# A change to a kernel

A Trainium2 kernel in raw Bass. Each change is traced through the code before it is run; then its result is given, and at the end why.

## The inputs

The reference program's inputs, by name, type and shape:

~~~text
x: float32 [6250, 256]
src: int32 [106250]
dst: int32 [106250]
L0_gnn_Wq1: float32 [64, 256]
L0_gnn_bq1: float32 [64]
L0_gnn_Wk1: float32 [64, 256]
L0_gnn_bk1: float32 [64]
L0_gnn_Wv1: float32 [64, 256]
L0_gnn_bv1: float32 [64]
L0_gnn_Ws1: float32 [64, 256]
L0_gnn_bs1: float32 [64]
L0_gnn_Wq2: float32 [64, 64]
L0_gnn_bq2: float32 [64]
L0_gnn_Wk2: float32 [64, 64]
L0_gnn_bk2: float32 [64]
L0_gnn_Wv2: float32 [64, 64]
L0_gnn_bv2: float32 [64]
L0_gnn_Ws2: float32 [64, 64]
L0_gnn_bs2: float32 [64]
L0_gnn_Wo: float32 [256, 64]
L0_gnn_bo: float32 [256]
L0_ffn_Wr: float32 [256, 8]
L0_ffn_br: float32 [8]
L0_ffn_W1: float32 [8, 256, 256]
L0_ffn_b1: float32 [8, 256]
L0_ffn_g1: float32 [8, 256]
L0_ffn_be1: float32 [8, 256]
L0_ffn_m1: float32 [8, 256]
L0_ffn_v1: float32 [8, 256]
L0_ffn_W2: float32 [8, 256, 256]
L0_ffn_b2: float32 [8, 256]
L0_ffn_g2: float32 [8, 256]
L0_ffn_be2: float32 [8, 256]
L0_ffn_m2: float32 [8, 256]
L0_ffn_v2: float32 [8, 256]
L0_ffn_Wo: float32 [8, 256, 256]
L0_ffn_bo: float32 [8, 256]
~~~

## The kernel

This version passes the check below. Parts that the changes do not touch are left out, as marked.

~~~python
from contextlib import ExitStack
import numpy as np
import concourse.bass as bass
from concourse import mybir
F32 = mybir.dt.float32
F32R = mybir.dt.float32r
BF16 = mybir.dt.bfloat16
I32 = mybir.dt.int32
ALU = mybir.AluOpType
ACT = mybir.ActivationFunctionType
AX = mybir.AxisListType
ts = bass.ts
P = 128
N, E, D = 6250, 106250, 256
HEADS, CH = 4, 16
HC = HEADS * CH
EXPERTS, HID = 8, 256
EXPERT_LAYERS = ("W1", "W2", "Wo")
KC = D // P
LN_EPS, BN_EPS, DEN_EPS = 1e-5, 1e-3, 1e-16
NT = -(-N // P)
NP = NT * P
GROUP = 7
NG = NT // GROUP
assert NG * GROUP == NT and NG % 2 == 1
STREAMS = 2
STEP = 512
TPB = STEP // P
UNROLL = 4
BLOCKS = -(-E // (STREAMS * STEP * UNROLL)) * UNROLL
STEPS = BLOCKS // UNROLL
EARLY = 1
HALF = BLOCKS * STEP
EP = STREAMS * HALF
ROW = HC + 2 * HEADS
DEN, MAX = HC, HC + HEADS
SCOLS = 128
SROWS = -(-E // SCOLS)
NEG = -3.0e38
SKIP = float(1 << 22)
Q0, K0, S0 = 0, HC, 3 * HC
PROJ = 4 * HC
HTOK = GROUP * P // 2
GTOK = GROUP * P
assert STEPS - 2 == len(EXPERT_LAYERS) * EXPERTS
def each_group(eng, body):
    body(0)
    with eng.Fori(1, NG) as g:
# ... lines 49 to 52 left out
class Steps:
    def __init__(self, eng, done, at=0):
        self.eng, self.done, self.at = eng, done, at
    def __call__(self, instruction):
        self.at = self.at + 1
        instruction.then_inc(self.done, 1)
        self.eng.wait_ge(self.done, self.at)
def build(nc, d):
    kv_t = nc.dram_tensor("kv_table", [NP, 2 * HC], F32, kind="Internal").ap()
    q_t = nc.dram_tensor("q_table", [NP, HC], F32, kind="Internal").ap()
    qz_t = nc.dram_tensor("q_at_starts", [EP, HC], F32, kind="Internal").ap()
    sum_t = nc.dram_tensor("running_sums", [EP, ROW], F32, kind="Internal").ap()
    mask_t = nc.dram_tensor("masks", [STREAMS, BLOCKS, 2 * STEP], BF16, kind="Internal").ap()
    qz_blocks = qz_t.rearrange("(b j p s) c -> b p j (s c)", j=TPB, p=P, s=STREAMS)
    sum_blocks = sum_t.rearrange("(b j p s) c -> b p j (s c)", j=TPB, p=P, s=STREAMS)
    kv_nodes = kv_t.rearrange("(i p) c -> p i c", p=P)
    q_nodes = q_t.rearrange("(i p) c -> p i c", p=P)
    with ExitStack() as whole:
        def keep(name, shape, dt=F32):
            return whole.enter_context(nc.sbuf_tensor(name, shape, dt))
# ... lines 73 to 76 left out
        start_row = keep("start_row", [P, NT], I32)
        end_row = keep("end_row", [P, NT], I32)
        span_bias = keep("span_bias", [P, NT])
        present = keep("present", [P, NT])
        cut_ix = keep("cut_ix", [16, 1], I32)
        cut_q = keep("cut_q", [16, HC])
        eps = keep("eps", [P, 1])
        skip = keep("skip", [P, NT, HC])
        edges = whole.enter_context(ExitStack())
        ix = edges.enter_context(nc.sbuf_tensor("ix", [P, BLOCKS, TPB * STREAMS], I32, side="right"))
        ix_in = whole.enter_context(nc.semaphore("ix_in"))
        kv_in = [whole.enter_context(nc.semaphore(f"kv_in{u}")) for u in range(UNROLL)]
        kv = edges.enter_context(nc.sbuf_tensor("kv", [P, UNROLL, TPB, STREAMS * 2 * HC], F32, side="right"))
        proj = first.enter_context(nc.sbuf_tensor("proj", [P, NT, PROJ], F32))
        def scatter_q(pool, done, g):
            for i in range(GROUP * g, GROUP * (g + 1)):
                pool.indirect_dma_start(qz_t, bass.IndirectOffsetOnAxis(start_row[:, i:i + 1], 0),
                                        proj[:, i, Q0:Q0 + HC], None,
                                        bounds_check=EP - 1, oob_is_err=False).then_inc(done, 16)
        def gather_cut(pool, stored, got):
            pool.wait_ge(stored, 16 * 2 * NG)
            pool.indirect_dma_start(cut_q[:, :], None, q_t, bass.IndirectOffsetOnAxis(cut_ix[:, :], 0),
                                    bounds_check=NP - 1, oob_is_err=False).then_inc(got, 16)
        def store_cut(sp, done, got, cut_done):
            sp.wait_ge(got, 16)
            sp.wait_ge(done, 16 * NT)
            sp.dma_start(qz_t[1:2, :], cut_q[0:1, :]).then_inc(cut_done, 16)
            sp.wait_ge(cut_done, 16)
        def gather_block(pool, b):
            for j in range(TPB):
                for s in range(STREAMS):
                    n = STREAMS * j + s
                    pool.indirect_dma_start(kv[:, b % UNROLL, j, 2 * HC * s:2 * HC * (s + 1)], None, kv_t,
                                            bass.IndirectOffsetOnAxis(ix[:, b, n:n + 1], 0)).then_inc(kv_in[b % UNROLL], 16)
# ... lines 111 to 121 stand in the diff
            step(step.eng.tensor_tensor(var, mean, mean, ALU.mult))
            step(step.eng.scalar_tensor_tensor(var, var, D / 4.0, stat[:, :, 2], ALU.mult, ALU.add))
            step(step.eng.tensor_tensor(var, var, stat[:, :, 5], ALU.add))
            step(step.eng.tensor_scalar(var, var, 1.0 / D, None, ALU.mult))
            step(step.eng.tensor_tensor(mean, stat[:, :, 1], stat[:, :, 4], ALU.add))
            step(step.eng.tensor_scalar(mean, mean, 0.5, None, ALU.mult))
        with ExitStack() as phase:
            def sb(name, shape, dt=F32):
                return phase.enter_context(nc.sbuf_tensor(name, shape, dt))
            def pb(name):
# ... lines 132 to 139 stand in the diff
            stat = sb("stat", [P, NT, 6])
            node_i = sb("node_i", [P, NT], I32)
            node = sb("node", [P, NT])
            samples_i = sb("samples_i", [P, SROWS], I32)
            samples = sb("samples", [P, SROWS])
            signs = sb("signs", [P, GROUP, SROWS], BF16)
            below = sb("below", [P, GROUP, SCOLS], BF16)
            half_less = sb("half_less", [P, NT])
            balance = sb("balance", [P, NT])
            found = sb("found", [P, NT])
            chunk_no = sb("chunk_no", [P, NT])
            chunk_ix = sb("chunk_ix", [P, NT], I32)
            chunk = sb("chunk", [P, NT, SCOLS], I32)
            start = sb("start", [P, NT + 1])
# ... lines 154 to 159 stand in the diff
            dst_b = sb("dst_b", [BLOCKS, STREAMS, STEP], I32)
            prev_b = sb("prev_b", [BLOCKS, STREAMS, STEP], I32)
            mask_b = sb("mask_b", [BLOCKS, STREAMS, 2, STEP], BF16)
            w1t = sb("w1t", [P, KC, PROJ])
            b1 = sb("b1", [P, PROJ])
            mean_less = sb("mean_less", [P, NT])
            xh = sb("xh", [P, 2, D])
            xT = sb("xT", [P, 2, KC, P])
            psT = [pb(f"psT{i}") for i in range(2)]
            psP = [pb(f"psP{i}") for i in range(4)]
            psN = pb("psN")
# ... lines 171 to 180 stand in the diff
            xhat_ready, turned, xT_ready, product, projected = (sem(n) for n in (
                "xhat_ready", "turned", "xT_ready", "product", "projected"))
            stored, scattered, cut_got, cut_done = (sem(n) for n in ("stored", "scattered", "cut_got", "cut_done"))
            samples_ready, counted, chunks, normed, row_step = (sem(n) for n in (
                "samples_ready", "counted", "chunks", "normed", "row_step"))
            block = phase.enter_context(nc.Block(no_gpsimd_drain=True))
            @block.sync
            def _(sp):
# ... lines 189 to 191 left out
                sp.dma_start(x_sb[:, :, :], d["x"].rearrange("(i p) c -> p i c", p=P)).then_inc(x_in, 16)
# ... lines 193 to 197 left out
                for m in range(FILLS):
                    if m >= len(filled):
                        sp.wait_ge(filled[m % len(filled)], 16 * (m // len(filled)))
                    if m == 2:
                        sp.wait_ge(masks_made, 1)
# ... lines 203 to 209 stand in the diff
            def _(pool):
                pool.iota(node_i[:, :], pattern=[[P, NT]], base=0, channel_multiplier=1).then_inc(numbered, 1)
                pool.memset(zeros[:, :], 0.0).then_inc(zeroed, 1)
                for m, v in ((identity, 0.0), (shift, 0.0), (wrap, 0.0), (head_sum, CH ** -0.5), (pick, 0.0)):
                    pool.memset(m[:, :], v).then_inc(made, 1)
                pool.wait_ge(made, 5)
                pool.affine_select(out=identity[:, :], in_=identity[:, :], compare_op=ALU.not_equal, fill=1.0,
                                   base=0, pattern=[[-1, P]], channel_multiplier=1).then_inc(constants, 1)
                pool.affine_select(out=shift[:, :], in_=shift[:, :], compare_op=ALU.not_equal, fill=1.0,
                                   base=-1, pattern=[[-1, P]], channel_multiplier=1).then_inc(constants, 1)
                pool.memset(wrap[0:1, P - 1:P], 1.0).then_inc(constants, 1)
                pool.affine_select(out=pick[:, :], in_=pick[:, :], compare_op=ALU.not_equal, fill=1.0,
                                   base=0, pattern=[[-CH, STREAMS * HEADS]], channel_multiplier=1).then_inc(constants, 1)
                blocks = head_sum[:, :].rearrange("p (j c) -> p j c", c=CH)
                pool.affine_select(out=blocks, in_=blocks, compare_op=ALU.is_ge, fill=0.0, base=0,
                                   pattern=[[-CH, P // CH], [0, CH]], channel_multiplier=1).then_inc(made, 1)
# ... lines 226 to 238 stand in the diff
                                                bounds_check=SROWS - 1, oob_is_err=False).then_inc(chunk_in[g], 16)
                for g in range(NG):
# ... lines 241 to 249 stand in the diff
                gather_cut(pool, stored, cut_got)
                pool.wait_ge(ix_in, 16)
                gather_early(pool)
            @block.scalar
            def _(act):
                act.wait_ge(samples_ready, 1)
                def group(g):
                    for u in range(GROUP):
                        t = GROUP * g + u
                        wait_past(act, counted, t - GROUP + 1)
                        act.activation(signs[:, u, :], samples[:, :], ACT.Sign, bias=half_less[:, ts(t, 1)], scale=-1.0,
                                       accum_out=balance[:, ts(t, 1)]).then_inc(counted, 1)
                each_group(act, group)
# ... lines 263 to 266 left out
                def group(g):
                    for k in range(GROUP + 1):
                        if k < GROUP:
                            t = GROUP * g + k
                            wait_past(act, turned, t if k == 0 else t - 1)
                            act.activation(xh[:, k % 2, :], x_sb[:, t, :], ACT.Identity, bias=mean_less[:, ts(t, 1)],
                                           scale=rstd[:, ts(t, 1)]).then_inc(xhat_ready, 1)
                        if k >= 1:
                            u, t = k - 1, GROUP * g + k - 1
                            act.wait_ge(turned, t + 1)
                            wait_past(act, product, t if u == 0 else t - 1)
                            act.activation(xT[:, u % 2, :, :].rearrange("p k n -> p (k n)"), psT[u % 2][:, 0:D],
                                           ACT.Copy).then_inc(xT_ready, 1)
                each_group(act, group)
            @block.tensor
            def _(pe):
                pe.wait_ge(constants, 5)
                pe.wait_ge(w_in, 32)
                def group(g):
                    for k in range(GROUP + 1):
                        if k < GROUP:
                            t = GROUP * g + k
                            pe.wait_ge(xhat_ready, t + 1)
                            pe.wait_ge(xT_ready, t if k == 0 else t - 1)
                            for c in range(KC):
                                ins = pe.transpose(psT[k % 2][:, P * c:P * (c + 1)], xh[:, k % 2, P * c:P * (c + 1)], identity[:, :])
                            ins.then_inc(turned, 1)
                        if k >= 1:
                            u, t = k - 1, GROUP * g + k - 1
                            pe.wait_ge(xT_ready, t + 1)
                            before = 4 if u >= 4 else GROUP - 4 if u < 3 else GROUP
                            wait_past(pe, projected, t - before + 1)
                            for c in range(KC):
                                ins = pe.matmul(psP[u % 4][:, 0:PROJ], xT[:, u % 2, c, :], w1t[:, c, :],
# ... lines 301 to 312 stand in the diff
                dve.memset(eps[:, :], LN_EPS).then_inc(eps_set, 1)
                step = Steps(dve, dve_step)
                dve.wait_ge(numbered, 1)
                step(dve.tensor_copy(node[:, :], node_i[:, :]))
                dve.wait_ge(samples_in, 16)
                step(dve.tensor_copy(samples[:, :], samples_i[:, :]))
                step(dve.tensor_scalar(half_less[:, :], node[:, :], -0.5, None, ALU.add))
                dve.sem_inc(samples_ready, 1)
                dve.wait_ge(edges_in, 32)
                step(dve.tensor_tensor(mask_b[:, :, 0, :], dst_b[:, :, :], prev_b[:, :, :], ALU.is_equal))
# ... lines 323 to 337 stand in the diff
                dve.sem_inc(normed, 1)
                dve.wait_ge(w_in, 32)
                def add_bias(g):
                    for k in range(GROUP):
                        t = GROUP * g + k
                        dve.wait_ge(product, t + 1)
                        dve.tensor_tensor(proj[:, t, :], psP[k % 4][:, 0:PROJ], b1[:, :], ALU.add).then_inc(projected, 1)
                def search(g):
                    of = ts(g, GROUP)
                    step_row = Steps(dve, row_step, 2 * g)
                    dve.wait_ge(chunks, g + 1)
# ... lines 349 to 360 stand in the diff
                dve.wait_ge(shifted, 1)
                step(dve.tensor_copy(nxt[:, :], psN[:, 0:NT]))
                first = start[:, 0:NT]
                step(dve.tensor_tensor(present[:, :], nxt[:, :], first, ALU.is_gt))
                step(dve.tensor_scalar(t0[:, :], first, float(HALF), 1.0 - 2 * HALF, ALU.is_ge, ALU.mult))
                step(dve.scalar_tensor_tensor(t0[:, :], first, 2.0, t0[:, :], ALU.mult, ALU.add))
# ... lines 367 to 379 stand in the diff
        q_in = [edge_sem(f"q_in{u}") for u in range(UNROLL)]
        mask_in = [edge_sem(f"mask_in{u}") for u in range(UNROLL)]
        rows_out = [edge_sem(f"rows_out{i}") for i in range(2)]
        cleared, kq_turned, v_turned, out_turned = (edge_sem(n) for n in ("cleared", "kq_turned", "v_turned", "out_turned"))
        q_held, kq_ready, logits_ready, carried, top_ready = (edge_sem(n) for n in (
            "q_held", "kq_ready", "logits_ready", "carried", "top_ready"))
# ... lines 386 to 388 left out
        def edge_phase(layer):
            with ExitStack() as phase:
                def sb(name, shape, dt=F32):
                    return phase.enter_context(nc.sbuf_tensor(f"{name}_{layer}", shape, dt))
                def pb(name):
                    return phase.enter_context(nc.psum_tensor(f"{name}_{layer}", [P, STEP], F32))
# ... lines 395 to 400 left out
                before = sb("before", [P, STEP])
# ... lines 402 to 417 left out
                def each_step(eng, body):
                    for i in range(past, past + peeled):
                        body(i)
                    with eng.Fori(past + peeled, past + STEPS) as i:
# ... lines 422 to 464 left out
                def _(pe):
                    def turn_kq(b, u, i):
# ... lines 467 to 470 left out
                        for j in range(TPB):
                            pe.transpose(kT[u % 2][:, P * j:P * (j + 1)], kv[:, u, j, 0::2], identity[:, :])
                            ins = pe.transpose(qT[:, P * j:P * (j + 1)], qz[:, u, j, :], identity[:, :])
                        ins.then_inc(kq_turned, 1)
# ... lines 475 to 479 left out
                    def turn_v(b, u, i):
                        wait_past(pe, weighted, b)
                        for j in range(TPB):
                            ins = pe.transpose(vT[:, P * j:P * (j + 1)], kv[:, u, j, 1::2], identity[:, :])
                        ins.then_inc(v_turned, 1)
                    def turn_results(b, u, i):
# ... lines 486 to 488 left out
                        for j in range(TPB):
                            of = slice(P * j, P * (j + 1))
                            pe.transpose(outT[:, of], run_v[:, u, of], identity[:, :])
                            pe.matmul(restT[:, 0, j, :], run_d[:, u, of], pick[:, :], start=True, stop=True)
                            ins = pe.matmul(restT[:, 1, j, :], top[:, u, of], pick[:, :],
                                            start=True, stop=True)
                        ins.then_inc(out_turned, 1)
                    each_block(pe, [turn_kq, logits, turn_v, turn_results])
                @block.vector
                def _(dve):
# ... lines 499 to 503 left out
                    if layer == 1:
                        dve.sem_inc(w_parted, 1)
# ... lines 506 to 509 left out
                    def hold_q(b, u, i):
# ... lines 511 to 514 left out
                        dve.tensor_tensor_scan(held_q[:, h, :], mask[:, u, 0, :], qT[:, :],
                                               held_q[:, 1 - h, STEP - 1:STEP], ALU.mult, ALU.add).then_inc(q_held, 1)
                        dve.wait_ge(q_held, b + 1)
                        wait_past(dve, logits_ready, b - 1)
                        dve.tensor_tensor(kq[:, h, :], kT[h][:, :], held_q[:, h, :], ALU.mult).then_inc(kq_ready, 1)
                    def maximum(b, u, i):
# ... lines 521 to 523 left out
                        dve.tensor_tensor(before[:, 0:1], top[:, (u - 1) % U, STEP - 1:STEP], mask[:, u, 1, 0:1],
                                          ALU.add).then_inc(carried, 1)
                        dve.wait_ge(carried, b + 1)
                        dve.wait_ge(logits_ready, b + 1)
                        dve.tensor_tensor_scan(before[:, 1:STEP], logit[:, 0:STEP - 1], mask[:, u, 1, 1:STEP],
                                               before[:, 0:1], ALU.max, ALU.add).then_inc(grown, 1)
# ... lines 530 to 534 left out
                    def sums(b, u, i):
# ... lines 536 to 538 left out
                        dve.tensor_tensor(wv[:, h, :], vT[:, :], ex[:, h, :], ALU.mult).then_inc(weighted, 1)
                        wait_past(dve, out_turned, b - U + 1)
                        wait_past(dve, d_summed, b)
                        dve.tensor_tensor_scan(run_d[:, u, :], keep_ex[:, :], ex[:, h, :],
                                               run_d[:, (u - 1) % U, STEP - 1:STEP], ALU.mult, ALU.add).then_inc(d_summed, 1)
                        dve.wait_ge(weighted, b + 1)
                        wait_past(dve, v_summed, b)
                        dve.tensor_tensor_scan(run_v[:, u, :], keep_ex[:, :], wv[:, h, :],
                                               run_v[:, (u - 1) % U, STEP - 1:STEP], ALU.mult, ALU.add).then_inc(v_summed, 1)
# ... lines 548 to 584 left out
        class NodeResults:
# ... lines 586 to 596 left out
            def distances(self, dve, step, of, fin):
                step(dve.tensor_tensor(self.mb[:, :, :], span_bias[:, of].unsqueeze(2).to_broadcast(all4),
                                       self.cut[:, MAX:MAX + HEADS].unsqueeze(1).to_broadcast(all4), ALU.add))
# ... lines 600 to 602 left out
            def sum_parts(self, dve, step, of, fin):
                step(dve.tensor_tensor(self.den[:, :, :], fin[:, :, DEN:DEN + HEADS], self.wx[:, :, 0, :], ALU.mult))
                step(dve.tensor_tensor(self.part[:, :, :], self.cut[:, DEN:DEN + HEADS].unsqueeze(1).to_broadcast(all4),
                                       self.wx[:, :, 1, :], ALU.mult))
                step(dve.scalar_tensor_tensor(self.den[:, :, :].rearrange("p i h -> p (i h)"), self.den[:, :, :].rearrange("p i h -> p (i h)"),
                                              DEN_EPS, self.part[:, :, :].rearrange("p i h -> p (i h)"), ALU.add, ALU.add))
                step(dve.reciprocal(self.den[:, :, :], self.den[:, :, :]))
                step(dve.tensor_tensor(self.den[:, :, :], self.den[:, :, :], present[:, of].unsqueeze(2).to_broadcast(all4), ALU.mult))
                step(dve.tensor_tensor(self.wx[:, :, :, :], self.wx[:, :, :, :], self.den[:, :, :].unsqueeze(2).to_broadcast([P, GROUP, 2, HEADS]), ALU.mult))
                step(dve.tensor_tensor(by_head(self.h[:, :, :]), by_head(fin[:, :, 0:HC]),
                                       self.wx[:, :, 0, :].unsqueeze(3).to_broadcast(all64), ALU.mult))
                step(dve.tensor_tensor(by_head(self.ov[:, :, :]), self.wx[:, :, 1, :].unsqueeze(3).to_broadcast(all64),
                                       self.cut[:, 0:HC].rearrange("p (h c) -> p h c", c=CH).unsqueeze(1).to_broadcast(all64), ALU.mult))
            def finish(self, dve, step, skip_path):
                step(dve.tensor_tensor(self.h[:, :, :], self.h[:, :, :], self.ov[:, :, :], ALU.add))
                step(dve.tensor_tensor(self.ov[:, :, :], self.h[:, :, :], skip_path, ALU.add))
# ... lines 619 to 622 left out
        def node_phase():
            with ExitStack() as phase:
                def sb(name, shape, dt=F32):
                    return phase.enter_context(nc.sbuf_tensor(f"{name}_n", shape, dt))
                def pb(name):
                    return phase.enter_context(nc.psum_tensor(f"{name}_n", [P, 512], F32))
                def sem(name):
                    return whole.enter_context(nc.semaphore(f"{name}_n"))
                G = GROUP
                AHEAD = 3
                fin = sb("fin", [P, NT, ROW])
# ... lines 634 to 638 left out
                fin_in = [sem(f"fin_in{g}") for g in range(NG)]
                w_in, cut_in, fins, weights_wanted, weights_ready, comb = (sem(n) for n in (
                    "w_in", "cut_in", "fins", "weights_wanted", "weights_ready", "comb"))
                ones, combined, turned, hT_ready, product, projected, skipped = (sem(n) for n in (
                    "ones", "combined", "turned", "hT_ready", "product", "projected", "skipped"))
                stored, scattered, cut_got, cut_done = (sem(n) for n in ("stored", "scattered", "cut_got", "cut_done"))
                block = phase.enter_context(nc.Block(no_gpsimd_drain=True))
                QUADS = (slice(0, 4), slice(4, G))
                def pair(n):
                    return slice(2 * n, min(2 * n + 2, G))
# ... lines 649 to 651 left out
                def _(sp):
                    sp.dma_start(res.cut[:, :], sum_t[2 * (HALF - 1)].partition_broadcast(P)).then_inc(cut_in, 16)
                    sp.dma_start(w_sb[:, :], d["proj2"]).then_inc(w_in, 16)
                    store_tables(sp, projected, 4, stored)
                    store_cut(sp, scattered, cut_got, cut_done)
                @block.gpsimd
                def _(pool):
# ... lines 659 to 663 left out
                    def announce(g):
                        pool.wait_ge(fin_in[g], 16 * G)
                        pool.sem_inc(fins, 1)
# ... lines 667 to 670 left out
                    for g in range(NG):
                        if g + AHEAD < NG:
                            gather(g + AHEAD)
                        if g + AHEAD - 1 < NG:
                            announce(g + AHEAD - 1)
                        pool.wait_ge(projected, 4 * (g + 1))
                        scatter_q(pool, scattered, g)
                    gather_cut(pool, stored, cut_got)
                    gather_early(pool)
                @block.tensor
                def _(pe):
                    pe.wait_ge(w_in, 16)
                    pe.wait_ge(ones, 1)
                    def group(g):
                        pe.wait_ge(combined, g + 1)
                        for n, tiles in enumerate(QUADS):
                            for k, u in enumerate(range(tiles.start, tiles.stop)):
                                ins = pe.matmul(psT[n][0:HC, P * k:P * (k + 1)], res.h[:, u, :], identity[:, :],
                                                start=True, stop=True)
                            ins.then_inc(turned, 1)
                        pe.wait_ge(hT_ready, 2 * g + 2)
                        for n in range(4):
                            wait_past(pe, skipped, 4 * g + n - 3)
                            for k, u in enumerate(range(pair(n).start, pair(n).stop)):
                                ins = pe.matmul(psP[n][:, PROJ * k:PROJ * (k + 1)], hT[:, P * u:P * (u + 1)], w_sb[:, :],
                                                start=True, stop=True)
                            ins.then_inc(product, 1)
                    each_group(pe, group)
                @block.scalar
                def _(act):
# ... lines 701 to 708 left out
                    def take_skip(g):
                        for n in range(4):
                            act.wait_ge(projected, 4 * g + n + 1)
                            tiles = bass.ds(G * g + pair(n).start, pair(n).stop - pair(n).start)
                            act.activation(skip[:, tiles, :], by_tile(psP[n], n)[:, :, S0:PROJ], ACT.Copy).then_inc(skipped, 1)
# ... lines 714 to 721 left out
                def _(dve):
# ... lines 723 to 725 left out
                    def combine(g):
# ... lines 727 to 730 left out
                        dve.sem_inc(weights_wanted, 1)
# ... lines 732 to 734 left out
                        res.finish(dve, step, proj[:, of, S0:PROJ]).then_inc(combined, 1)
                    def take_projections(g):
                        for n in range(4):
                            dve.wait_ge(product, 4 * g + n + 1)
                            tiles = bass.ds(G * g + pair(n).start, pair(n).stop - pair(n).start)
                            dve.tensor_copy(proj[:, tiles, 0:S0], by_tile(psP[n], n)[:, :, 0:S0]).then_inc(projected, 1)
# ... lines 741 to 745 left out
        def expert_phase():
            with ExitStack() as phase:
                def sb(name, shape, dt=F32):
                    return phase.enter_context(nc.sbuf_tensor(f"{name}_x", shape, dt))
                def pb(name):
                    return phase.enter_context(nc.psum_tensor(f"{name}_x", [P, 512], F32))
                def sem(name):
                    return whole.enter_context(nc.semaphore(f"{name}_x"))
                G = GROUP
# ... lines 755 to 764 left out
                stat = sb("stat", [P, G, 6])
# ... lines 766 to 790 left out
                consts_in, bn_in, bn_eps_set, bn_rooted, bn_step, folded, wr_split = (sem(n) for n in (
                    "consts_in", "bn_in", "bn_eps_set", "bn_rooted", "bn_step", "folded", "wr_split"))
                fin_in, x_in, combined, weights_wanted, weights_ready, comb = (sem(n) for n in (
                    "fin_in", "x_in", "combined", "weights_wanted", "weights_ready", "comb"))
                residual, stats_done, aggregated, rooted, norm, y_ready, y_high = (sem(n) for n in (
                    "residual", "stats_done", "aggregated", "rooted", "norm", "y_ready", "y_high"))
                smax, gap_ready, exp_ready, gate_ready, bias_added = (sem(n) for n in (
                    "smax", "gap_ready", "exp_ready", "gate_ready", "bias_added"))
                ones, stacked, stack_in = sem("ones"), sem("stacked"), sem("stack_in")
                in_bank, bank_read = sem("in_bank"), [sem(f"bank_read{i}") for i in range(2)]
                formed, relued, parted, out_formed, added, stored = (sem(n) for n in (
# ... lines 802 to 804 left out
                TURN_H, PROJECT, TURN_Y = 0, 2, 6
                ROUTE, TURN_GATE, BIAS = 10, 11, 13
# ... lines 807 to 837 left out
                def _(sp):
                    sp.sem_inc(stored, 16)
# ... lines 840 to 852 left out
                    with sp.Fori(0, NG) as g:
                        sp.wait_ge(added, FREE_ADDED + OUTS * (g + 1))
                        sp.dma_start(d["out"].rearrange("(i p) c -> p i c", p=P)[:, ts(g, G), :],
                                     total[:, :, :]).then_inc(stored, 16)
                    sp.wait_ge(stored, 16 * (NG + 1))
                @block.gpsimd
                def _(pool):
# ... lines 860 to 870 left out
                    pool.wait_ge(x_in, 16 * NG)
                @block.tensor
                def _(pe):
                    pe.sem_inc(out_formed, FREE_OUT)
                    pe.wait_ge(consts_in, 16 * CONSTS)
                    def before(p):
                        def turn_h():
                            pe.wait_ge(combined, p + 1)
                            for n, tiles in enumerate(QUADS):
                                wait_free(pe, p, TURN_H + n)
                                for k, u in enumerate(range(tiles.start, tiles.stop)):
                                    ins = pe.matmul(bank_of(TURN_H + n)[:, P * k:P * (k + 1)], h_parts[:, u, :].bitcast(F32), identity[:, :],
                                                    start=True, stop=True)
                                ins.then_inc(in_bank, 1)
                        def project(uses):
                            def go():
                                wait_read(pe, p, TURN_H)
                                wait_read(pe, p, TURN_H + 1)
                                for n in uses:
                                    wait_free(pe, p, PROJECT + n)
                                    for k, u in enumerate(range(pairs(n).start, pairs(n).stop)):
                                        out, of = bank_of(PROJECT + n)[:, D * k:D * (k + 1)], slice(P * u, P * (u + 1))
                                        pe.matmul(out, hT[:, of], wo_hi[:, :], start=True, stop=False)
                                        ins = pe.matmul(out, hT_one[:, of], wo_lo[:, :], start=False, stop=True)
                                    ins.then_inc(in_bank, 1)
                            return go
                        def turn_y(uses):
                            def go():
                                pe.wait_ge(y_ready, p + 1)
                                for n in uses:
                                    wait_free(pe, p, TURN_Y + n)
                                    for k, u in enumerate(range(pairs(n).start, pairs(n).stop)):
                                        for c in range(KC):
                                            at = 2 * P * c + P * k
                                            ins = pe.transpose(bank_of(TURN_Y + n)[:, at:at + P], y[:, u, P * c:P * (c + 1)], identity[:, :])
                                    ins.then_inc(in_bank, 1)
# ... lines 907 to 914 left out
                    def experts(g, pieces):
                        def hidden(e, layer):
                            n0 = place[e, layer]
                            for m in range(LH):
                                for half in range(2):
# ... lines 920 to 923 left out
                                    for c in range(KC):
                                        hi, lo = (y_hi, y_lo) if layer == 0 else (hid_hi[0], hid_lo[0])
                                        w_at = slice(HID * c + P * m, HID * c + P * (m + 1))
                                        ins = product(psH[n % len(psH)][:, 0:HTOK], c == 0, c == KC - 1,
                                                      (w_hi[:, EXPERTS * layer + e, w_at], w_lo[:, EXPERTS * layer + e, w_at]),
                                                      (hi[:, c, of], lo[:, c, of]))
                                    ins.then_inc(formed, 1)
                        def outputs(e):
                            pe.wait_ge(parted, FREE_PARTED + PER * g + place[e, 1] + 4)
                            for u in range(G):
                                n, of = G * e + u, slice(P * u, P * (u + 1))
                                pe.wait_ge(added, FREE_ADDED + OUTS * g + max(0, n + 1 - len(psO)))
                                for c in range(KC):
                                    w_at = slice(HID * c, HID * (c + 1))
                                    ins = product(psO[n % len(psO)][:, 0:D], c == 0, c == KC - 1,
                                                  (hid_hi[1][:, c, of], hid_lo[1][:, c, of]),
                                                  (w_hi[:, EXPERTS * 2 + e, w_at], w_lo[:, EXPERTS * 2 + e, w_at]))
                                ins.then_inc(out_formed, 1)
                        def route():
                            wait_free(pe, g, ROUTE)
                            for u in range(G):
# ... lines 945 to 950 left out
                                ins = pe.matmul(both, y_hi[:, 1, of], wr_parts[:, 1, :, :], start=False, stop=True)
                            ins.then_inc(in_bank, 1)
                        def turn_gate():
                            pe.wait_ge(gate_ready, g + 1)
                            for n, tiles in enumerate(QUADS):
                                wait_free(pe, g, TURN_GATE + n)
                                for k, u in enumerate(range(tiles.start, tiles.stop)):
                                    ins = pe.transpose(bank_of(TURN_GATE + n)[0:3 * EXPERTS, P * k:P * (k + 1)],
                                                       gate_parts[:, u, :, :].rearrange("p k e -> p (k e)").bitcast(F32), identity[:, :])
                                ins.then_inc(in_bank, 1)
                        def biases(uses):
                            wait_read(pe, g, TURN_GATE)
                            wait_read(pe, g, TURN_GATE + 1)
                            for n in uses:
                                wait_free(pe, g, BIAS + n)
                                for k, u in enumerate(range(pairs(n).start, pairs(n).stop)):
                                    ins = pe.matmul(bank_of(BIAS + n)[:, D * k:D * (k + 1)], gT[:, P * u:P * (u + 1)], bo24[:, :],
                                                    start=True, stop=True)
                                ins.then_inc(in_bank, 1)
# ... lines 970 to 991 left out
                def _(act):
                    act.sem_inc(relued, FREE_RELUED)
# ... lines 994 to 1065 left out
                def _(dve):
                    dve.sem_inc(parted, FREE_PARTED)
                    dve.sem_inc(added, FREE_ADDED)
# ... lines 1069 to 1077 left out
                    dve.sem_inc(folded, 1)
# ... lines 1079 to 1090 left out
                    dve.sem_inc(stacked, 1)
                    every = [P, G, EXPERTS]
                    COMB, NORM, SMAX = res.DISTANCES + res.SUMS + res.FINISH + 2, 8, 8
                    def before(p):
                        of = ts(p, G)
                        def sum_parts():
                            dve.wait_ge(fin_in, 16 * G * (p + 1))
                            res.distances(dve, Steps(dve, comb, COMB * p), of, fin)
                            dve.sem_inc(weights_wanted, 1)
# ... lines 1100 to 1107 left out
                        def add_x(uses):
                            def go():
# ... lines 1110 to 1114 left out
                                dve.tensor_tensor(x[:, tiles, :], x[:, tiles, :], y[:, tiles, :], ALU.add).then_inc(residual, 1)
                            return go
                        def statistics():
                            dve.wait_ge(residual, 2 * p + 2)
                            for u in range(G):
                                ins = dve.bn_stats(stat[:, u, :], x[:, u, :])
                            ins.then_inc(stats_done, 1)
                        def moments():
                            dve.wait_ge(stats_done, p + 1)
                            layer_norm_moments(Steps(dve, norm, NORM * p), mv[:, :, 0], mv[:, :, 1], stat)
                            dve.sem_inc(aggregated, 1)
                        def normalise():
                            dve.wait_ge(rooted, p + 1)
                            Steps(dve, norm, NORM * p + 7)(dve.reciprocal(rstd[:, :], rstd[:, :]))
                            for u in range(G):
                                ins = dve.tensor_scalar(y[:, u, :], x[:, u, :], mv[:, u, 0:1], rstd[:, u:u + 1], ALU.subtract, ALU.mult)
                            ins.then_inc(y_ready, 1)
# ... lines 1132 to 1144 left out
                    def experts(g, pieces):
# ... lines 1146 to 1154 left out
                        def score():
# ... lines 1156 to 1161 left out
                            dve.sem_inc(bank_read[ROUTE % 2], 1)
                            step(dve.tensor_reduce(red[:, :], gate[:, :, :], AX.X, ALU.max))
                            step(dve.tensor_tensor(gate[:, :, :], gate[:, :, :], red[:, :].unsqueeze(2).to_broadcast(every), ALU.subtract))
                            dve.sem_inc(gap_ready, 1)
# ... lines 1166 to 1173 left out
                        def add_biases(e, uses):
                            dve.wait_ge(added, FREE_ADDED + OUTS * g + G * e)
                            for n in uses:
                                tiles = pairs(n)
                                wait_in_bank(dve, g, BIAS + n)
                                dve.tensor_tensor(total[:, tiles, :], total[:, tiles, :],
                                                  bank_of(BIAS + n)[:, 0:(tiles.stop - tiles.start) * D].rearrange("p (u c) -> p u c", c=D),
                                                  ALU.add).then_inc(bias_added, 1)
                            dve.wait_ge(bias_added, 4 * g + uses[-1] + 1)
                            for n in uses:
                                dve.sem_inc(bank_read[(BIAS + n) % 2], 1)
                        def add_output(e, u):
# ... lines 1186 to 1190 left out
                            dve.scalar_tensor_tensor(total[:, u, :], psO[n % len(psO)][:, 0:D], gate[:, u, e:e + 1], so_far[:, u, :],
                                                     ALU.mult, ALU.add).then_inc(added, 1)
                        def add_outputs(e):
                            if e == 0:
                                dve.wait_ge(stored, 16 * g + 16)
# ... lines 1196 to 1269 left out
~~~

## The check

Each version is built for the chip and then run in the instruction-level simulator with its race detector on. The run must end, and the outputs must be finite and agree with the reference within bounds. A version can fail by a data race, a semaphore race, a deadlock, NaN or inf, wrong values, a read of memory that it has not written, or a refusal by the build. The simulator fills memory that was never written with NaN and refuses most reads of bytes that still belong to an earlier tile.

## Change 1, to the kernel above

~~~diff
--- before.py
+++ after.py
@@ -111,11 +111,13 @@
         def gather_early(pool):
             for b in range(EARLY):
                 gather_block(pool, b)
+        def store_group(sp, projected, per_group, stored, g):
+            sp.wait_ge(projected, per_group * g + per_group)
+            sp.dma_start(kv_nodes[:, ts(g, GROUP), :], proj[:, ts(g, GROUP), K0:S0]).then_inc(stored, 16)
+            sp.dma_start(q_nodes[:, ts(g, GROUP), :], proj[:, ts(g, GROUP), Q0:K0]).then_inc(stored, 16)
         def store_tables(sp, projected, per_group, stored):
             with sp.Fori(0, NG) as g:
-                sp.wait_ge(projected, per_group * g + per_group)
-                sp.dma_start(kv_nodes[:, ts(g, GROUP), :], proj[:, ts(g, GROUP), K0:S0]).then_inc(stored, 16)
-                sp.dma_start(q_nodes[:, ts(g, GROUP), :], proj[:, ts(g, GROUP), Q0:K0]).then_inc(stored, 16)
+                store_group(sp, projected, per_group, stored, g)
             sp.wait_ge(stored, 16 * 2 * NG)
         def layer_norm_moments(step, mean, var, stat):
             step(step.eng.tensor_tensor(mean, stat[:, :, 1], stat[:, :, 4], ALU.subtract))
@@ -132,8 +134,10 @@
                 return phase.enter_context(nc.psum_tensor(name, [P, 512], F32))
             def sem(name):
                 return whole.enter_context(nc.semaphore(name))
-            FILLS = 16
-            fill = qz_t.rearrange("(p r) c -> p (r c)", p=P).rearrange("p (m k n) -> m p k n", m=FILLS, k=32 // FILLS)
+            FILLS, IN_FLIGHT = 16, 4
+            BEFORE_STARTS = 3
+            fill = qz_t.rearrange("(m p k r) c -> m p k (r c)", m=FILLS, p=P, k=32 // FILLS)
+            ROUND = HALF * IN_FLIGHT // FILLS
             x_sb = sb("x_sb", [P, NT, D])
             mv = sb("mv", [P, NT, 2])
             rstd = sb("rstd", [P, NT])
@@ -154,6 +158,10 @@
             nxt = sb("nxt", [P, NT])
             t0 = sb("t0", [P, NT])
             t1 = sb("t1", [P, NT])
+            in_second = sb("in_second", [P, NG])
+            furthest = sb("furthest", [P, NG])
+            rounds = sb("rounds", [P, NG])
+            fill_wanted = sb("fill_wanted", [P, NG], I32)
             shift = sb("shift", [P, P])
             wrap = sb("wrap", [P, P])
             zeros = sb("zeros", [P, EP * HC // P // 32])
@@ -171,10 +179,11 @@
             x_in, w_in, edges_in, samples_in, cut_in = (sem(n) for n in (
                 "x_in", "w_in", "edges_in", "samples_in", "cut_in"))
             zeroed, constants, numbered, made = (sem(n) for n in ("zeroed", "constants", "numbered", "made"))
-            filled = [sem(f"filled{n}") for n in range(4)]
+            filled = [sem(f"filled{n}") for n in range(IN_FLIGHT)]
+            fill_wanted_set, fill_passed, fill_there = (sem(n) for n in ("fill_wanted_set", "fill_passed", "fill_there"))
             chunk_in = [sem(f"chunk_in{g}") for g in range(NG)]
-            pool_step, started, shifted = (sem(n) for n in (
-                "pool_step", "started", "shifted"))
+            chunk_set, started, shifted = (sem(n) for n in (
+                "chunk_set", "started", "shifted"))
             dve_step, stats_done, aggregated, rooted, eps_set = (sem(n) for n in (
                 "dve_step", "stats_done", "aggregated", "rooted", "eps_set"))
             rows_ready, masks_made, masks_out = sem("rows_ready"), sem("masks_made"), sem("masks_out")
@@ -203,7 +212,16 @@
                         for s in range(STREAMS):
                             sp.dma_start(mask_t[s], mask_b[:, s, :, :].rearrange("b m c -> b (m c)")).then_inc(masks_out, 16)
                     sp.dma_start(fill[m], zeros[:, :].unsqueeze(1).to_broadcast([P, 32 // FILLS, EP * HC // P // 32])).then_inc(filled[m % len(filled)], 16)
-                store_tables(sp, projected, GROUP, stored)
+                sp.wait_ge(fill_wanted_set, 1)
+                for g in range(NG):
+                    filled_by = sp.value_load(fill_wanted[0:1, g:g + 1], min_val=16, max_val=16 * FILLS // IN_FLIGHT)
+                    for fill_part in filled:
+                        sp.wait_ge(fill_part, filled_by)
+                        sp.sem_inc(fill_passed, 1)
+                    sp.wait_ge(fill_passed, IN_FLIGHT * (g + 1))
+                    sp.sem_inc(fill_there, 1)
+                    store_group(sp, projected, GROUP, stored, g)
+                sp.wait_ge(stored, 16 * 2 * NG)
                 sp.wait_ge(masks_out, 16 * STREAMS)
                 store_cut(sp, scattered, cut_got, cut_done)
             @block.gpsimd
@@ -226,13 +244,8 @@
                 pool.wait_ge(made, 6)
                 pool.affine_select(out=blocks, in_=blocks, compare_op=ALU.is_ge, fill=0.0, base=CH - 1,
                                    pattern=[[CH, P // CH], [0, CH]], channel_multiplier=-1).then_inc(constants, 1)
-                step = Steps(pool, pool_step)
                 for g in range(NG):
-                    of = slice(GROUP * g, GROUP * (g + 1))
-                    pool.wait_ge(counted, GROUP * (g + 1))
-                    step(pool.tensor_scalar(chunk_no[:, of], balance[:, of], 0.5, SROWS / 2.0 - 1, ALU.mult, ALU.add))
-                    step(pool.tensor_scalar(chunk_no[:, of], chunk_no[:, of], 0.0, None, ALU.max))
-                    step(pool.tensor_copy(chunk_ix[:, of], chunk_no[:, of]))
+                    pool.wait_ge(chunk_set, g + 1)
                     for i in range(GROUP * g, GROUP * (g + 1)):
                         pool.indirect_dma_start(chunk[:, i, :], None, d["edge_rows"],
                                                 bass.IndirectOffsetOnAxis(chunk_ix[:, i:i + 1], 0),
@@ -241,9 +254,8 @@
                     pool.wait_ge(chunk_in[g], 16 * GROUP)
                     pool.sem_inc(chunks, 1)
                 pool.wait_ge(rows_ready, 1)
-                for fill_part in filled:
-                    pool.wait_ge(fill_part, 16 * FILLS // len(filled))
                 for g in range(NG):
+                    pool.wait_ge(fill_there, g + 1)
                     pool.wait_ge(projected, GROUP * (g + 1))
                     scatter_q(pool, scattered, g)
                 pool.wait_ge(cut_in, 16)
@@ -301,12 +313,12 @@
                                                 start=(c == 0), stop=(c == KC - 1))
                             ins.then_inc(product, 1)
                 group(0)
-                with pe.Fori(1, NG // 2 + 1) as g:
+                with pe.Fori(1, BEFORE_STARTS) as g:
                     group(g)
                 pe.wait_ge(started, 1)
                 pe.matmul(psN[:, 0:NT], shift[:, :], start[:, 0:NT], start=True, stop=False)
                 pe.matmul(psN[:, 0:NT], wrap[:, :], start[:, 1:NT + 1], start=False, stop=True).then_inc(shifted, 1)
-                with pe.Fori(NG // 2 + 1, NG) as g:
+                with pe.Fori(BEFORE_STARTS, NG) as g:
                     group(g)
             @block.vector
             def _(dve):
@@ -323,15 +335,30 @@
                 step(dve.memset(mask_b[0:1, 1, 0, 0:1], 0.0))
                 step(dve.tensor_scalar(mask_b[:, :, 1, :], mask_b[:, :, 0, :], -NEG, NEG, ALU.mult, ALU.add))
                 dve.sem_inc(masks_made, 1)
+                def choose_chunks(g):
+                    of = slice(GROUP * g, GROUP * (g + 1))
+                    dve.wait_ge(counted, GROUP * (g + 1))
+                    step(dve.tensor_scalar(chunk_no[:, of], balance[:, of], 0.5, SROWS / 2.0 - 1, ALU.mult, ALU.add))
+                    step(dve.tensor_scalar(chunk_no[:, of], chunk_no[:, of], 0.0, None, ALU.max))
+                    step(dve.tensor_copy(chunk_ix[:, of], chunk_no[:, of]))
+                    dve.sem_inc(chunk_set, 1)
+                def statistics(g):
+                    for i in range(GROUP * g, GROUP * (g + 1)):
+                        ins = dve.bn_stats(stat[:, i, :], x_sb[:, i, :])
+                    ins.then_inc(stats_done, 1)
+                for g in range(3):
+                    choose_chunks(g)
                 dve.wait_ge(x_in, 16)
-                with dve.Fori(0, NG) as g:
-                    for u in range(GROUP):
-                        ins = dve.bn_stats(stat[:, ts(GROUP * g + u, 1), :].rearrange("p i c -> p (i c)"), x_sb[:, GROUP * g + u, :])
-                    ins.then_inc(stats_done, 1)
+                for g in range(3):
+                    statistics(2 * g)
+                    statistics(2 * g + 1)
+                    choose_chunks(3 + g)
+                statistics(NG - 1)
                 dve.wait_ge(stats_done, NG)
                 step_norm = Steps(dve, stats_done, NG)
                 layer_norm_moments(step_norm, mv[:, :, 0], mv[:, :, 1], stat)
                 dve.sem_inc(aggregated, 1)
+                choose_chunks(NG - 1)
                 dve.wait_ge(rooted, 1)
                 step_norm(dve.reciprocal(rstd[:, :], rstd[:, :]))
                 step_norm(dve.scalar_tensor_tensor(mean_less[:, :], mv[:, :, 0], -1.0, rstd[:, :], ALU.mult, ALU.mult))
@@ -349,12 +376,13 @@
                     step_row(dve.tensor_tensor(below[:, :, :], chunk[:, of, :],
                                                node[:, of].unsqueeze(2).to_broadcast([P, GROUP, SCOLS]), ALU.is_lt))
                     step_row(dve.tensor_reduce(found[:, of], below[:, :, :], AX.X, ALU.add))
-                with dve.Fori(0, NG // 2) as g:
-                    add_bias(g)
-                    search(2 * g)
-                    search(2 * g + 1)
-                add_bias(NG // 2)
-                search(NG - 1)
+                with dve.Fori(0, 4) as g:
+                    search(g)
+                add_bias(0)
+                search(4)
+                add_bias(1)
+                search(5)
+                search(6)
                 step(dve.memset(start[:, NT:NT + 1], float(E)))
                 step(dve.scalar_tensor_tensor(start[:, 0:NT], chunk_no[:, :], float(SCOLS), found[:, :], ALU.mult, ALU.add))
                 dve.sem_inc(started, 1)
@@ -367,13 +395,22 @@
                 step(dve.tensor_scalar(t1[:, :], present[:, :], -SKIP, SKIP, ALU.mult, ALU.add))
                 step(dve.tensor_tensor(start_row[:, :], t0[:, :], t1[:, :], ALU.add))
                 dve.sem_inc(rows_ready, 1)
+                step(dve.tensor_scalar(in_second[:, :], start[:, 0:NT:GROUP], -1.0, 0.0, ALU.add, ALU.max))
+                step(dve.tensor_scalar(in_second[:, :], in_second[:, :], float(HALF), -float(HALF), ALU.is_ge, ALU.mult))
+                step(dve.tensor_scalar(furthest[:, :], start[:, GROUP:NT + 1:GROUP], -1.0, 0.0, ALU.add, ALU.max))
+                step(dve.tensor_tensor(furthest[:, :], furthest[:, :], in_second[:, :], ALU.add))
+                step(dve.tensor_scalar(rounds[:, :], furthest[:, :], float(ROUND), 1.0, ALU.is_ge, ALU.add))
+                for n in range(2, FILLS // IN_FLIGHT):
+                    step(dve.scalar_tensor_tensor(rounds[:, :], furthest[:, :], float(n * ROUND), rounds[:, :], ALU.is_ge, ALU.add))
+                step(dve.tensor_scalar(fill_wanted[:, :], rounds[:, :], 16.0, None, ALU.mult))
+                dve.sem_inc(fill_wanted_set, 1)
                 step(dve.tensor_scalar(t0[:, :], first, float(HALF), None, ALU.is_lt))
                 step(dve.scalar_tensor_tensor(t0[:, :], nxt[:, :], float(HALF), t0[:, :], ALU.is_gt, ALU.mult))
                 step(dve.tensor_scalar(span_bias[:, :], t0[:, :], -NEG, NEG, ALU.mult, ALU.add))
                 step(dve.tensor_scalar(nxt[:, :], nxt[:, :], -1.0, 0.0, ALU.add, ALU.max))
                 step(dve.tensor_scalar(t0[:, :], nxt[:, :], float(HALF), 1.0 - 2 * HALF, ALU.is_ge, ALU.mult))
                 step(dve.scalar_tensor_tensor(end_row[:, :], nxt[:, :], 2.0, t0[:, :], ALU.mult, ALU.add))
-                with dve.Fori(NG // 2 + 1, NG) as g:
+                with dve.Fori(2, NG) as g:
                     add_bias(g)
         def edge_sem(name):
             return whole.enter_context(nc.semaphore(name))
~~~

### Trace

1. Hunks, in order.
- `store_group` is split out of `store_tables`. It touches `projected`, `stored`, `kv_nodes` and `q_nodes`.
- `fill` is re-viewed as `(m p k r) c`. `IN_FLIGHT = 4`, `BEFORE_STARTS = 3` and `ROUND` are new.
- New tiles `in_second`, `furthest`, `rounds` and `fill_wanted`, each [P, 7].
- Semaphores `fill_wanted_set`, `fill_passed`, `fill_there` and `chunk_set` arrive. `pool_step` goes.
- SP waits by a loaded `fill_wanted`, signals `fill_there`, and stores each group.
- Pool loses the chunk arithmetic and the four `filled` waits. It now waits on `chunk_set` and `fill_there`.
- PE loops become groups 1..2, then psN, then 3..6.
- DVE gains `choose_chunks`, unrolled statistics, a new search/add_bias order, the fill counts, and a tail `Fori(2, NG)`.

2. Sizes. NT = 49, NG = 7, BLOCKS = 104, HALF = 53248, EP = 106496. In the fill view, r = 106496/(16·128·2) = 26, and 26·64 = 1664 columns. `zeros` has 106496·64/128/32 = 1664 columns, so the shapes agree. Fill m covers rows 6656m to 6656m + 6655.

3. Does the round arithmetic name the right fills? Four fills cover 26624 interleaved rows, which is 13312 positions of each stream, and ROUND = 53248·4/16 = 13312. Position p of either stream lies in round p//13312. `rounds` starts at (furthest >= 13312) + 1 and adds the comparisons for n = 2 and 3, so it lies in 1..4. `fill_wanted` is 16..64, matching `min_val` and `max_val`. Slice 0:49:7 has 7 entries (0..42), and 7:50:7 has 7 entries (7..49). Column 49 is written by `memset(start[:, NT:NT + 1], float(E))`.

4. What of a group that straddles HALF? `in_second` stays 0 and `furthest` is at least 53248, giving 4 rounds, the conservative answer. A group starting exactly at HALF also gets 4. The last group has furthest = 106249 − 53248 = 53001, so 4 rounds, and every fill has landed before the last scatter. Partition 0 of each column holds the group's first node, which is what `fill_wanted[0:1, g:g + 1]` loads.

5. Can `filled` be met by mixed increments? Before fill m >= 4 SP executes `sp.wait_ge(filled[m % len(filled)], 16 * (m // len(filled)))`, so each semaphore has at most one DMA outstanding. When SP reaches the loop, each has passed 48, and only a wait for 64 can block. The Trainium skill's page on DMA asks for one semaphore per in-flight slot, and this keeps that. A scatter released early writes rows outside the round still in flight, by step 3. SP adds 4 to `fill_passed` per group and waits for 4(g+1), which is consistent.

6. Chunk choice on DVE. `samples_ready` is raised before the first `choose_chunks`, so ACT can count all 49 tiles without DVE. Groups 0..2 are chosen first, 3..5 between statistics, and 6 after `aggregated`. All seven precede the first `search`. Pool's gather loop needs `chunk_set` = 7 before it signals any `chunks`; that value arrives before DVE waits on `chunks`. There is no cycle here. `stats_done` receives 6 + 1 = 7 increments before `Steps(dve, stats_done, NG)`. The value below − 1 is an exact integer, so the cast is safe.

7. DVE's order around `started`: searches 0..3, `add_bias(0)`, search 4, `add_bias(1)`, searches 5 and 6, start rows, `dve.sem_inc(started, 1)`, then `dve.wait_ge(shifted, 1)`. Each `add_bias` raises `projected` seven times, so at `shifted` the total is 14. The next increments come only from `with dve.Fori(2, NG) as g`, at the very end of the block.

8. PE's order: `group(0)`, `Fori(1, BEFORE_STARTS)` = groups 1 and 2, then `pe.wait_ge(started, 1)` and the psN matmuls that raise `shifted`. Does group 2 need more than 14? Its guard is `before = 4 if u >= 4 else GROUP - 4 if u < 3 else GROUP` with `wait_past(pe, projected, t - before + 1)`.
- Group 0: u=4, t=4 wants 1, supplied by `add_bias(0)`.
- Group 1: u=0, t=7 wants 5. u=4, t=11 wants 8, u=6, t=13 wants 10. `add_bias(0)` supplies the 5, and `add_bias(1)` the 8 and the 10 as products arrive.
- Group 2: u=0, t=14 wants 12. u=1 wants 13, u=2 wants 14, and u=3, t=17 wants 17 − 7 + 1 = 11. All are met by 14.
- Group 2: u=4, t=18 wants 18 − 4 + 1 = 15. Only 14 exist.

9. Is the body of `wait_past`, not printed, able to make 15 harmless? Its other uses fix the meaning as waiting for that count once positive: `wait_past(act, counted, t - GROUP + 1)` protects `signs[:, u, :]` from tile t − 7, whose completion is count t − 6. Here bank psP[0] still holds tile 14 of group 2, which DVE must read before tile 18 overwrites it. Count 15 is that read.

10. Can `projected` reach 15 otherwise? The printed producer in this phase is `add_bias` alone. DVE cannot enter `add_bias(2)` until `shifted`. `shifted` is raised by PE's second psN matmul, after the group 2 loop in program order. PE is an in-order stream and is held at tile 18. The cycle is PE → `projected` 15 → DVE → `shifted` → PE, with nothing data-dependent in it.

11. Did the former counts close this? Before the change PE ran groups 0..3 ahead of psN and DVE projected groups 0..3 (28 tiles) ahead of `shifted`. Group 3's largest need was 27 − 4 + 1 = 24, at u=6. Now PE runs three groups ahead while DVE drains two. Four banks hide only tiles 14..17 of the third.

12. Remaining places. SP waits for `fill_wanted_set`, raised after `shifted`, so it stalls with DVE, and Pool stalls on `rows_ready`. These follow from the same cycle. The new tiles add about 112 bytes per partition. `value_load` reads an I32 entry written and waited on by DVE. No earlier certain fault appears.

13. Weighing: the fill rounds and chunk move hold together, while the three-against-two group count blocks on every schedule before any output exists. The forecast is a deadlock, with PE waiting for `projected` 15 and DVE waiting for `shifted` 1.

Verdict before the run: it deadlocks (chance of passing: 2 in 100).

### Result

The version deadlocked.

~~~text
DeadlockException: Deadlock detected!
simulate(): machine quiescent with 19 timeline(s) still parked — deadlock:
  Core 0: PE waits for DVE, DVE waits for PE.
  The program has branches, so an instruction said to be still to come may never run.
  Core 0: PE is stuck at I-1035 (Matmult, kernel.py:312): projected (Sem143) is 14 and must be >= 15. DVE I-1425 (TensorTensor, kernel.py:371) would add 1, but comes 26 instructions after I-1373, where DVE is stuck; 6 more instructions would add to it.
  Core 0: DVE is stuck at I-1373 (TensorCopy, kernel.py:39
~~~

## Trying a fix

Steps 8 to 10 found this: PE's Matmult lacks `projected` 15 of I-1425, behind DVE's TensorCopy I-1373, likely the `nxt` copy awaiting `shifted`; the message is cut there. `BEFORE_STARTS = 3` outruns two `add_bias` calls; 2 matches them and `dve.Fori(2, NG)`.

~~~diff
--- before.py
+++ after.py
@@ -136,5 +136,5 @@
                 return whole.enter_context(nc.semaphore(name))
             FILLS, IN_FLIGHT = 16, 4
-            BEFORE_STARTS = 3
+            BEFORE_STARTS = 2
             fill = qz_t.rearrange("(m p k r) c -> m p k (r c)", m=FILLS, p=P, k=32 // FILLS)
             ROUND = HALF * IN_FLIGHT // FILLS
~~~

PE now runs groups 0 and 1 before psN. Their largest need is `projected` 10, and 14 are supplied, so `shifted` arrives and groups 2 to 6 meet `dve.Fori(2, NG)`. No tile or semaphore is added. `pe.Fori(1, 2)` becomes a one-pass loop. The remaining risk is a fault the deadlock hid in `value_load` or the fill waits, whose arithmetic and order hold on recount. Chance of passing: 88 in 100.

The patched version passed the check.

The pass bears out the group mismatch and shows no second fault in the fill waits or the chunk choice; it was not run on a chip. The patch cures the cycle and leaves the bank guards as they were. It gives up PE's run through group 2 ahead of psN, of which tiles 14 to 17 could have stayed. Another place is DVE: `add_bias(2)` before `started`, with the last loop from 3.

## Why change 1 failed

The deciding rule is in the code: two in-order engines must not each wait for an increment that the other makes only later. The earlier kernel had the same psN matmuls, but four groups on each side: 28 projections against a largest need of 24. The Trainium skill's page on debugging hangs gives an unsatisfiable set of semaphore waits as a cause, so a chip would hang too (not run).

The trace in hindsight. The forecast was right, and by the real cause: steps 8 and 10 hold, and the message confirms both counts and the mutual wait. It is cut before it names `shifted`; that DVE waits there is read from the order of the code. Step 9 inferred the unprinted body of `wait_past` from its uses; the reported "must be >= 15" bears out that reading. Steps 3 to 6, on the fill rounds and the chunk choice, gain support from the patched version, which keeps those lines and passes; that pass settles nothing about the chip.

To carry over. When work is moved across a two-way handshake between engines, count for each side the increments made before its blocking wait, and compare them with the largest count of those increments that the other side waits for before its own signal. Where buffer reuse sets that count, go through it tile by tile within the last group.
